# A change to a kernel

A Trainium2 kernel in Tile. Each change is traced through the code before it is run; then its result is given, and at the end why.

## The inputs

From the reference program:

~~~python
kernel_name = 'mk_perceiver_d1_seqx_r2_97bf9a'
~~~

The reference program's inputs, by name, type and shape:

~~~text
x: float32 [4, 128, 512]
ctx_1024: float32 [4, 2048, 512]
fside_BxS2_0: float32 [4, 2048]
mask_BxS2_bk0: bool [4, 2048]
L0_xattn_Wq_w: float32 [512, 512]
L0_xattn_Wq_b: float32 [512]
L0_xattn_Wkv_w: float32 [1024, 512]
L0_xattn_Wkv_b: float32 [1024]
L0_xattn_out_w: float32 [512, 512]
L0_xattn_out_b: float32 [512]
L0_attn_Wq: float32 [512, 512]
L0_attn_bq: float32 [512]
L0_attn_Wk: float32 [512, 512]
L0_attn_bk: float32 [512]
L0_attn_Wv: float32 [512, 512]
L0_attn_bv: float32 [512]
L0_attn_Wo: float32 [512, 512]
L0_attn_bo: float32 [512]
L0_ffn_gate_w: float32 [512, 8]
L0_ffn_w1: float32 [8, 512, 2048]
L0_ffn_w2: float32 [8, 2048, 512]
~~~

## The kernel

This version passes the check below. Parts that the changes do not touch are left out, as marked.

~~~python
from contextlib import ExitStack
import concourse.bass as bass
import concourse.tile as tile
from concourse import mybir
from concourse._compat import with_exitstack
from concourse.masks import make_identity
F32 = mybir.dt.float32
BF16 = mybir.dt.bfloat16
I32 = mybir.dt.int32
U8 = mybir.dt.uint8
AF = mybir.ActivationFunctionType
ALU = mybir.AluOpType
AX = mybir.AxisListType
PSUM = bass.MemoryType.PSUM
P = 128
B, S, D = 4, 128, 512
SK = 2048
H, DH = 16, 32
NE, FF = 8, 2048
CAP = 32
C = D // P
KB = SK // 512
NB = SK // P
CAPS = (1, 2, 4, 4)
# ... lines 25 to 31 stand in the diff
MASKED = -3.0e38
FLOOR = -1.0e38
@with_exitstack
def perceiver_layer(
    ctx: ExitStack,
    tc: tile.TileContext,
    x,
    ctx_b,
    side,
    mask,
    xq_w,
    xk_w,
    xv_w,
    xo_w,
# ... lines 46 to 49 left out
    aq_w,
    ak_w,
    av_w,
    ao_w,
# ... lines 54 to 60 left out
    out,
):
    nc = tc.nc
    const = ctx.enter_context(tc.tile_pool(name="const", bufs=1))
    small = ctx.enter_context(tc.tile_pool(name="small", bufs=2))
    dram = ctx.enter_context(tc.tile_pool(name="dram", bufs=1, space=bass.MemoryType.DRAM))
    wpool = ctx.enter_context(tc.tile_pool(name="wpool", bufs=7))
# ... lines 68 to 76 stand in the diff
        nc.scalar.dma_start(out=t, in_=src)
        return t
    def rows(src, name):
        t = const.tile([P, D], F32, name=name)
        nc.scalar.dma_start(out=t, in_=src.partition_broadcast(P))
        return t
    def bank(tag, name, shape=None):
        return psum.tile(shape or [P, 512], F32, tag=tag, name=name, bufs=BANKS[tag])
    nblk = B * NB
    mask_sb = const.tile([nblk, P], U8, name="mask_sb")
# ... lines 87 to 95 stand in the diff
    nc.gpsimd.memset(ones, 1.0)
    def steps(name, n, row, per_row, per_col, value=1.0):
        t = pre.tile([nblk, B, n], F32, name=name)
        nc.gpsimd.affine_select(
            out=t, in_=ones[:nblk, : B * n].rearrange("p (b t) -> p b t", b=B),
            compare_op=ALU.is_ge, fill=0.0, base=row, pattern=[[per_col, B], [0, n]], channel_multiplier=per_row,
        )
        return t
    same = steps("same", NB, 0, 1, -NB)
    nc.gpsimd.affine_select(
        out=same, in_=same,
        compare_op=ALU.is_ge, fill=0.0, base=NB - 1, pattern=[[NB, B], [0, NB]], channel_multiplier=-1,
    )
    before = pre.tile([nblk, B, NB], F32, name="before")
    nc.gpsimd.affine_select(
        out=before, in_=same,
        compare_op=ALU.is_ge, fill=0.0, base=-1, pattern=[[NB, B], [1, NB]], channel_multiplier=-1,
    )
    from_b = pre.tile([nblk, B - 1], F32, name="from_b")
    nc.gpsimd.affine_select(
        out=from_b, in_=ones[:nblk, : B - 1],
        compare_op=ALU.is_ge, fill=0.0, base=-NB, pattern=[[-NB, B - 1]], channel_multiplier=1,
    )
    batch = pre.tile([nblk, 1], F32, name="batch")
    nc.vector.tensor_reduce(batch, from_b, AX.X, ALU.add)
    scratch_i = pre.tile([P, 8, P], I32, name="scratch_i")
    nc.gpsimd.iota(scratch_i[:nblk, 0, :B], pattern=[[1, B]], base=0, channel_multiplier=0)
    for p in range(B):
        nc.gpsimd.iota(
            scratch_i[:nblk, 1, BASE[p] : BASE[p] + CAPS[p]], pattern=[[1, CAPS[p]]], base=16 * p + 1, channel_multiplier=0
# ... lines 126 to 128 left out
    codes = pre.tile([nblk, NS], F32, name="codes")
    nc.vector.tensor_copy(codes, scratch_i[:nblk, 1, :NS])
    nc.gpsimd.iota(scratch_i[:nblk, 2, :], pattern=[[0, P]], base=0, channel_multiplier=P)
    first = pre.tile([nblk, P], F32, name="first")
    nc.vector.tensor_copy(first, scratch_i[:nblk, 2, :])
    nc.gpsimd.iota(scratch_i[:, 3, :2], pattern=[[nblk, 2]], base=-nblk, channel_multiplier=1)
# ... lines 135 to 137 left out
    order = pre.tile([nblk, B], F32, name="order")
    nc.vector.tensor_scalar(order, each, batch, None, op0=ALU.subtract)
    first_x = pre.tile([nblk, P], F32, name="first_x")
    nc.vector.tensor_scalar(first_x, ones[:nblk, :], batch, P / NB, op0=ALU.mult, op1=ALU.mult)
# ... lines 142 to 144 left out
    nc.vector.tensor_scalar(own, each, batch, float(B), op0=ALU.is_equal, op1=ALU.mult)
    nsame = pre.tile([nblk, nblk], F32, name="nsame")
    nc.vector.tensor_scalar_mul(nsame, same.rearrange("p b t -> p (b t)"), -float(B))
    zeros = pre.tile([nblk, P], F32, name="zeros")
    nc.vector.memset(zeros, 0.0)
    pad = pre.tile([nblk + 1, P], F32, name="pad")
    nc.vector.memset(pad, MASKED)
    keyb_dram = dram.tile([nblk + 1, P], F32, name="keyb_dram")
    nc.gpsimd.dma_start(out=keyb_dram[nblk : nblk + 1, :], in_=pad[nblk : nblk + 1, :])
    mask_f = pre.tile([nblk, P], F32, name="mask_f")
# ... lines 155 to 165 stand in the diff
    more = pre.tile([nblk, B], F32, name="more")
    nc.vector.tensor_add(more, ps[:nblk, :B], order)
    fewer = pre.tile([nblk, B], F32, name="fewer")
    pos = pre.tile([nblk, 1], F32, name="pos")
    nc.vector.tensor_scalar(fewer, more, 0.0, None, op0=ALU.is_lt, op1=ALU.add, accum_out=pos)
    code = pre.tile([nblk, 1], F32, name="code")
    nc.vector.tensor_scalar(code, pos, 16.0, 1.0, op0=ALU.mult, op1=ALU.add)
    nc.vector.tensor_scalar(code, code, ps_rank[:nblk, :1], flag, op0=ALU.add, op1=ALU.mult)
    chosen = pre.tile([nblk, NS], F32, name="chosen")
    taken_n = pre.tile([nblk, 1], F32, name="taken_n")
# ... lines 176 to 187 stand in the diff
    )
    keyrow = const.tile([NS, 1], I32, name="keyrow")
    nc.vector.tensor_scalar(keyrow, ps[:NS, :1], float(nblk), None, op0=ALU.add)
    perm = const.tile([1, B], I32, name="perm")
    nc.vector.tensor_copy(perm, ps[:1, 8 : 8 + B])
    beyond = pre.tile([nblk, 1], F32, name="beyond")
    nc.vector.tensor_sub(beyond, flag, taken_n)
    ps = bank("mm", "ps_over")
    nc.tensor.matmul(
        ps[:, :1], lhsT=beyond.to_broadcast([nblk, P]), rhs=ones[:nblk, :1], start=True, stop=True
# ... lines 198 to 200 left out
    fits = const.tile([P, 1], F32, name="fits")
    nc.vector.tensor_scalar(fits, ps[:, :1], 0.0, None, op0=ALU.is_equal)
    nc.vector.copy_predicated(pad[:nblk, :], mask_sb, zeros)
    nc.vector.tensor_add(side_sb, side_sb, pad[:nblk, :])
    nc.scalar.dma_start(out=keyb_dram[:nblk, :], in_=side_sb)
    ident = const.tile([P, P], F32, name="ident")
    make_identity(nc, ident)
    nc.gpsimd.iota(scratch_i[:, 4, :CAP], pattern=[[1, CAP]], base=1, channel_multiplier=0)
    slot = const.tile([P, CAP], F32, name="slot")
    nc.vector.tensor_copy(slot, scratch_i[:, 4, :CAP])
    pre_pool.__exit__(None, None, None)
# ... lines 212 to 215 left out
    xq_bc = columns(xq_b, "xq_bc")
    xk_bc = columns(xk_b, "xk_bc")
    xk_bs = const.tile([P, C], F32, name="xk_bs")
    nc.scalar.mul(xk_bs, xk_bc, SCALE)
    xv_br = rows(xv_b, "xv_br")
    xo_br = rows(xo_b, "xo_br")
    def layer_norm(dst, src, name, pool=True):
        stats = small.tile([P, nc.vector.BN_STATS_DIM], F32, tag="stats", name=f"st_{name}")
        nc.vector.bn_stats(stats, src)
        mv = small.tile([P, nc.vector.BN_AGGR_DIM], F32, tag="mv", name=f"mv_{name}")
        nc.vector.bn_aggr(mv, stats)
        rstd = small.tile([P, 1], F32, tag="rstd", name=f"rs_{name}")
        if pool:
            nc.vector.tensor_scalar(rstd, mv[:, 1:2], LN_EPS, None, op0=ALU.add)
            nc.gpsimd.tensor_tensor(rstd, rstd, power, ALU.pow)
        else:
            nc.scalar.activation(rstd, mv[:, 1:2], AF.Sqrt, bias=eps)
            nc.vector.reciprocal(rstd, rstd)
# ... lines 234 to 244 stand in the diff
            nc.tensor.matmul(ps, lhsT=lhs(c), rhs=rhs(c), start=(c == 0), stop=(c == C - 1))
        return ps
    def normalized(att_t, av, total, c, name):
        inv0 = small.tile([P, 4], F32, tag="inv0", name=f"inv0_{name}")
        nc.vector.reciprocal(inv0, total)
        inv = small.tile([P, 4, DH], F32, tag="inv", name=f"inv_{name}")
        nc.vector.tensor_copy(inv, inv0.unsqueeze(2).to_broadcast([P, 4, DH]))
        nc.tensor.matmul(
            av[:, 1, :], lhsT=inv.rearrange("p r d -> p (r d)"), rhs=ident, start=True, stop=True
        )
# ... lines 255 to 293 stand in the diff
    )
    with tc.If(n_over > 0):
        with tc.tile_pool(name="la", bufs=1, side="right") as la:
            w_o = weight(xo_w, "w_o_l")
            xn_t = la.tile([P, C, S], F32, tag="xn_t", name="lxn_t")
            for b in range(B):
                xb = la.tile([P, D], F32, tag="xb", name=f"lxb_{b}")
                nc.sync.dma_start(out=xb, in_=x[b])
                xn = small.tile([P, D], F32, tag="xn", name=f"lxn_{b}")
                layer_norm(xn, xb, f"l{b}", pool=False)
                xn_t = la.tile([P, C, S], F32, tag="xn_t", name=f"lxn_t_{b}")
                transpose_rows(xn_t, xn, f"l{b}")
                qb = la.tile([P, C, S], F32, tag="qb", name=f"lqb_{b}")
                for c in range(C):
                    ps = bank("mm", f"lq_{b}_{c}", [P, P])
                    for i in range(C):
                        nc.tensor.matmul(
                            ps, lhsT=w_q[:, i, c * P : (c + 1) * P], rhs=xn_t[:, i, :],
                            start=(i == 0), stop=(i == C - 1),
                        )
                    nc.scalar.activation(qb[:, c, :], ps, AF.Identity, bias=xq_bc[:, c : c + 1])
                att_t = small.tile([P, C, S], F32, tag="att_t", name=f"latt_t_{b}")
                for c in range(C):
                    av = bank("av", f"lav_{b}_{c}", [P, 2, S])
                    total = small.tile([P, 4], F32, tag="total", name=f"ltotal_{b}_{c}")
                    cs = slice(c * P, (c + 1) * P)
                    kt = la.tile([P, SK], F32, tag="kt", name=f"lkt_{b}_{c}")
                    vs = la.tile([P, NB, P], F32, tag="vs", name=f"lvs_{b}_{c}")
                    for kb in range(KB):
                        cx = la.tile([P, 4, C * P], F32, tag="cx", name=f"lcx_{b}_{c}_{kb}")
                        j0 = (b * NB + kb * 4) * P
                        nc.sync.dma_start(
                            out=cx, in_=ctx_b[j0 : j0 + 4 * P, :].rearrange("(w p) f -> p w f", p=P)
# ... lines 327 to 330 left out
                        nc.scalar.activation(
                            kt[:, kb * 512 : (kb + 1) * 512], ps, AF.Identity,
                            bias=xk_bs[:, c : c + 1], scale=SCALE,
# ... lines 334 to 342 left out
                    for r in range(4):
                        rr = slice(r * DH, (r + 1) * DH)
                        n = f"{b}_{c}_{r}"
                        sc = la.tile([P, SK], F32, tag="sc", name=f"lsc_{n}")
                        top = small.tile([P, KB], F32, tag="ltop", name=f"ltop_{n}")
                        for kb in range(KB):
# ... lines 349 to 353 left out
                            bias = la.tile([P, 512], F32, tag="bias", name=f"lbias_{n}_{kb}")
                            j0 = b * NB + kb * 4
                            nc.sync.dma_start(
                                out=bias,
                                in_=keyb_dram[j0 : j0 + 4, :].rearrange("j k -> (j k)").partition_broadcast(P),
                            )
                            nc.vector.tensor_tensor_reduce(
                                out=sc[:, kb * 512 : (kb + 1) * 512], in0=ps, in1=bias, scale=1.0,
                                scalar=FLOOR, op0=ALU.add, op1=ALU.max, accum_out=top[:, kb : kb + 1],
                            )
                        ntop = small.tile([P, 1], F32, tag="lntop", name=f"lntop_{n}")
                        nc.vector.tensor_reduce(ntop, top, AX.X, ALU.max, negate=True)
                        nc.scalar.activation(sc, sc, AF.Exp, bias=ntop, accum_out=total[:, r : r + 1])
                        for kb in range(KB):
                            tp = bank("tr", f"ltp_{n}_{kb}", [P, 4, P])
                            for i in range(4):
                                k0 = (4 * kb + i) * P
                                nc.tensor.transpose(tp[:, i, :], sc[:, k0 : k0 + P], ident)
                            pt = la.tile([P, 4, P], F32, tag="pt", name=f"lpt_{n}_{kb}")
                            nc.vector.tensor_copy(pt, tp)
                            for i in range(4):
                                nc.tensor.matmul(
                                    av[rr, 0, :], lhsT=vs[:, 4 * kb + i, rr], rhs=pt[:, i, :],
                                    start=(kb == 0 and i == 0), stop=(kb == KB - 1 and i == 3),
                                )
                    normalized(att_t, av, total, c, f"l{b}_{c}")
                ps = project(lambda i: att_t[:, i, :], lambda i: w_o[:, i, :], f"lo{b}")
                res = la.tile([P, D], F32, tag="res", name=f"lres_{b}")
                nc.vector.tensor_copy(res, ps)
                nc.sync.dma_start(out=longer[b * S : (b + 1) * S, :], in_=res)
            for i in range(B):
                res = la.tile([P, D], F32, tag="res", name=f"lres2_{i}")
# ... lines 386 to 441 stand in the diff
            nc.vector.tensor_scalar_mul(ntop, top, -1.0)
            for r in range(4):
                for g in range(per):
                    nc.scalar.activation(
# ... lines 446 to 526 stand in the diff
                nc.tensor.matmul(
                    banks[r][:, c, :], lhsT=a_kt[rr, c, :], rhs=a_qt[rr, c, :], start=True, stop=True
# ... lines 529 to 569 stand in the diff
                gate, lhsT=xn_t[:, c, :], rhs=gw[:, c, :], start=(c == 0), stop=(c == C - 1)
            )
        ntop = small.tile([P, 1], F32, tag="g_top", name=f"g_top_{b}")
        nc.vector.tensor_reduce(ntop, gate, AX.X, ALU.max, negate=True)
        probs = small.tile([P, NE], F32, tag="g_prob", name=f"g_prob_{b}")
        total = small.tile([P, 1], F32, tag="g_total", name=f"g_total_{b}")
# ... lines 576 to 581 stand in the diff
        nc.vector.tensor_copy(left, tp[:NE, :])
        for n in range(CAP // 8):
            best = small.tile([NE, 8], F32, tag="best", name=f"best_{b}_{n}")
            nc.vector.max(best, left)
            nc.vector.match_replace(left, best, left, -1.0)
        taken = small.tile([NE, S], F32, tag="taken", name=f"taken_{b}")
        nc.vector.tensor_scalar(taken, left, 0.0, None, op0=ALU.is_lt)
# ... lines 589 to 594 stand in the diff
        nc.vector.tensor_copy(place, tp[:, :NE])
        pick = small.tile([P, NE, CAP], F32, tag="pick", name=f"pick_{b}")
        nc.vector.tensor_tensor(
            pick,
            place.unsqueeze(2).to_broadcast([P, NE, CAP]),
            slot.unsqueeze(1).to_broadcast([P, NE, CAP]),
            ALU.is_equal,
        )
# ... lines 603 to 610 stand in the diff
                    ps[:, i, :, :], lhsT=xn[:, c * P : (c + 1) * P], rhs=pick, start=True, stop=True
                )
            cc = slice(2 * half, 2 * half + 2)
            if half == 0:
# ... lines 615 to 639 stand in the diff
        return t
    def expert_weights(e):
# ... lines 642 to 655 stand in the diff
        for i in range(4):
            nc.tensor.transpose(
# ... lines 658 to 672 stand in the diff
            for i in range(4):
                for c in range(C):
                    nc.tensor.matmul(
                        ph[:, i, :],
                        lhsT=first_w[f][:, c, i * P : (i + 1) * P],
                        rhs=xin_t[:, c, e, :, :],
# ... lines 679 to 682 left out
        py = pf.tile([P, D], F32, tag="py", name=f"py_{e}")
        for f in range(FF // P):
            nc.tensor.matmul(
                py,
                lhsT=hid[:, f, :],
                rhs=second_w[f // 4][:, f % 4, :],
                start=(f == 0),
                stop=(f == FF // P - 1),
            )
        ys = fa.tile([P, D], F32, tag="ys", name=f"ys_{e}")
        nc.vector.tensor_copy(ys, py)
        for b in range(B):
            bs = slice(b * CAP, (b + 1) * CAP)
# ... lines 696 to 708 stand in the diff
        fin = fa.tile([P, D], F32, tag="fin", name=f"fin_{b}", bufs=B)
        nc.vector.tensor_add(fin, xs[:, b, :], half_o)
        nc.sync.dma_start(out=out[bass.ds(home[b], 1), :, :].rearrange("o t d -> (o t) d"), in_=fin)
def kernel(**inputs):
    import numpy as np
    import concourse.bacc as bacc
    from concourse.bass_utils import run_bass_kernel_spmd
# ... lines 716 to 719 left out
    laid = {
        "x": a["x"],
        "ctx_b": a["ctx_1024"].reshape(B, NB, P, C, P).transpose(0, 1, 4, 3, 2).reshape(B * NB * P, C * P),
        "side": a["fside_BxS2_0"],
        "mask": a["mask_BxS2_bk0"],
        "xq_w": a["L0_xattn_Wq_w"].T,
        "xk_w": wkv[:D].T,
        "xv_w": wkv[D:].T,
        "xo_w": a["L0_xattn_out_w"].T,
        "xq_b": cols(a["L0_xattn_Wq_b"]),
        "xk_b": cols(bkv[:D]),
        "xv_b": bkv[D:],
        "xo_b": a["L0_xattn_out_b"],
        "aq_w": a["L0_attn_Wq"].T,
        "ak_w": a["L0_attn_Wk"].T,
        "av_w": a["L0_attn_Wv"].T,
        "ao_w": a["L0_attn_Wo"].T,
# ... lines 737 to 746 left out
    for name, v in laid.items():
        v = np.ascontiguousarray(v)
        arrays[f"in_{name}"] = v
        args.append(
            nc.dram_tensor(f"in_{name}", v.shape, mybir.dt.from_np(v.dtype), kind="ExternalInput").ap()
        )
    args.append(nc.dram_tensor("out_0", (B, S, D), F32, kind="ExternalOutput").ap())
# ... lines 754 to 757 left out
~~~

## The check

Each version is built for the chip and then run in the instruction-level simulator with its race detector on. The run must end, and the outputs must be finite and agree with the reference within bounds. A version can fail by a data race, a semaphore race, a deadlock, NaN or inf, wrong values, a read of memory that it has not written, or a refusal by the build. The simulator fills memory that was never written with NaN and refuses most reads of bytes that still belong to an earlier tile. Tile gives a tile its slot at its first write; tiles of one tag take their slots in the order in which the code first writes them, while other ready work may be reordered; a deadlock over slots is found when the kernel is built.

## Change 1, to the kernel above

~~~diff
--- before.py
+++ after.py
@@ -25,7 +25,7 @@
 BASE = (0, 1, 3, 7)
 GROUPS = ((0, 3), (3, 4), (7, 4))
 NS = sum(CAPS)
-BANKS = {"mm": 5, "tr": 2, "av": 1}
+BANKS = {"s0": 1, "s1": 1, "s2": 1, "s3": 1, "mm": 1, "tr": 2, "av": 1}
 LN_EPS = 1e-5
 LO, HI = 1e-7, 1.0 - 1e-7
 SCALE = DH**-0.5
@@ -68,9 +68,12 @@
     moe = ctx.enter_context(tc.tile_pool(name="moe", bufs=1))
     psum_pool = tc.tile_pool(name="psum", bufs=1, space=PSUM)
     psum = psum_pool.__enter__()
-    def weight(src, name):
+    def weight(src, name, after=None):
         t = wpool.tile([P, C, D], F32, tag="w", name=name)
-        nc.sync.dma_start(out=t, in_=src.rearrange("(c p) o -> p c o", p=P))
+        load = nc.sync.dma_start(out=t, in_=src.rearrange("(c p) o -> p c o", p=P))
+        if after is not None:
+            order_only = mybir.DependencyInfo(mybir.DependencyClass.NoSync, mybir.DependencyReason.SCHED_ONLY)
+            tc.add_manual_dep(load.ins, after.ins.name, order_only, reason="buffers in order")
         return t
     def columns(src, name):
         t = const.tile([P, C], F32, name=name)
@@ -87,9 +90,12 @@
     side_sb = const.tile([nblk, P], F32, name="side_sb")
     nc.scalar.dma_start(out=mask_sb, in_=mask.rearrange("b (j k) -> (b j) k", k=P))
     nc.scalar.dma_start(out=side_sb, in_=side.rearrange("b (j k) -> (b j) k", k=P))
+    x_in = wpool.tile([P, B, D], F32, tag="w", name="x_in")
+    for b in range(B):
+        nc.sync.dma_start(out=x_in[:, b, :], in_=x[b])
+    w_q = weight(xq_w, "w_q")
     w_k = weight(xk_w, "w_k")
     w_v = weight(xv_w, "w_v")
-    w_q = weight(xq_w, "w_q")
     pre_pool = tc.tile_pool(name="pre", bufs=1)
     pre = pre_pool.__enter__()
     ones = const.tile([P, P], F32, name="ones")
@@ -155,11 +161,11 @@
     nc.vector.tensor_copy(mask_f, mask_sb)
     flag = pre.tile([nblk, 1], F32, name="flag")
     nc.vector.tensor_reduce(flag, mask_f, AX.X, ALU.max)
-    ps = bank("mm", "ps_counts")
+    ps = bank("s0", "ps_counts")
     flags = flag.to_broadcast([nblk, nblk])
     nc.tensor.matmul(ps[:nblk, :B], lhsT=flags, rhs=own, start=True, stop=False)
     nc.tensor.matmul(ps[:nblk, :B], lhsT=nsame, rhs=flag.to_broadcast([nblk, B]), start=False, stop=True)
-    ps_rank = bank("mm", "ps_rank")
+    ps_rank = bank("s1", "ps_rank")
     nc.tensor.matmul(
         ps_rank[:nblk, :1], lhsT=before.rearrange("p b t -> p (b t)"), rhs=flag, start=True, stop=True
     )
@@ -176,12 +182,12 @@
     nc.vector.tensor_scalar(chosen, codes, code, None, op0=ALU.is_equal, op1=ALU.add, accum_out=taken_n)
     at = pre.tile([nblk, B], F32, name="at")
     nc.vector.tensor_scalar(at, each, pos, None, op0=ALU.is_equal)
-    ps = bank("mm", "ps_block")
+    ps = bank("s2", "ps_block")
     nc.tensor.matmul(ps[:, :NS], lhsT=first, rhs=chosen, start=True, stop=True)
     nc.tensor.matmul(ps[:, NS : NS + B], lhsT=first_x, rhs=at, start=True, stop=True)
     block = const.tile([P, NS + B], I32, name="block")
     nc.vector.tensor_scalar(block, ps[:, : NS + B], part, None, op0=ALU.add)
-    ps = bank("mm", "ps_keyrow")
+    ps = bank("s3", "ps_keyrow")
     nc.tensor.matmul(ps[:NS, :1], lhsT=chosen, rhs=past[:nblk, 0:1], start=True, stop=True)
     nc.tensor.matmul(
         ps[:1, 8 : 8 + B], lhsT=batch16, rhs=at, start=True, stop=True
@@ -234,11 +240,11 @@
         nc.vector.tensor_scalar(
             dst, src, mv[:, 0:1], rstd, op0=ALU.subtract, op1=ALU.mult
         )
-    def transpose_rows(dst, src, name):
+    def transpose_rows(dst, src, name, copy=nc.vector.tensor_copy):
         pt = bank("tr", f"tp_{name}", [P, C, P])
         for c in range(C):
             nc.tensor.transpose(pt[:, c, :], src[:, c * P : (c + 1) * P], ident)
-        nc.vector.tensor_copy(dst, pt)
+        copy(dst, pt)
     def project(lhs, rhs, name, tag="mm"):
         ps = bank(tag, f"ps_{name}", [P, D])
         for c in range(C):
@@ -255,39 +261,70 @@
         inv_t = small.tile([P, S], F32, tag="inv_t", name=f"inv_t_{name}")
         nc.scalar.copy(inv_t, av[:, 1, :])
         nc.vector.tensor_mul(att_t[:, c, :], av[:, 0, :], inv_t)
-    def queries(n):
-        xnt = wpool.tile([P, C, B * S], F32, tag="w", name=f"xnt{n}")
-        for i in range(B):
-            xn = small.tile([P, D], F32, tag="xn", name=f"xn{n}_{i}")
-            layer_norm(xn, xs[:, i, :], f"x{n}{i}", pool=False)
-            transpose_rows(xnt[:, :, i * S : (i + 1) * S], xn, f"x{n}{i}")
-        qt = wpool.tile([P, C, B * S], F32, tag="w", name=f"qt{n}")
+    rotation = ["s0", "s1", "s2", "s3", "mm"]
+    def spare():
+        rotation.append(rotation.pop(0))
+        return rotation[-1]
+    def queries():
+        xnt = wpool.tile([P, C, B * S], F32, tag="w", name="xnt")
+        for b in range(B):
+            xn = small.tile([P, D], F32, tag="xn", name=f"xn_{b}")
+            layer_norm(xn, x_in[:, b, :], f"x{b}", pool=False)
+            transpose_rows(xnt[:, :, b * S : (b + 1) * S], xn, f"x{b}", nc.scalar.copy)
+        qt = wpool.tile([P, C, B, S], F32, tag="w", name="qt")
         for c in range(C):
-            ps = project(
-                lambda i: w_q[:, i, c * P : (c + 1) * P], lambda i: xnt[:, i, :], f"q{n}{c}"
+            ps = project(lambda i: w_q[:, i, c * P : (c + 1) * P], lambda i: xnt[:, i, :], f"q{c}", spare())
+            nc.scalar.activation(
+                qt[:, c, :, :].rearrange("p b t -> p (b t)"), ps, AF.Identity, bias=xq_bc[:, c : c + 1]
             )
-            nc.scalar.activation(qt[:, c, :], ps, AF.Identity, bias=xq_bc[:, c : c + 1])
-        return qt
+            nc.sync.dma_start(
+                out=q_dram.rearrange("(b p) (c t) -> p b c t", p=P, t=S)[:, :, c, :], in_=qt[:, c, :, :]
+            )
+    class Clock:
+        t = 0.0
+    def always():
+        return True
+    def pe(cost):
+        Clock.t += cost
+        return Clock.t
+    def run(stages):
+        live = [[s, 0.0, always] for s in stages]
+        while live:
+            able = [e for e in live if e[2]()]
+            assert able, "every stage waits for another"
+            now = [e for e in able if e[1] <= Clock.t]
+            e = now[0] if now else min(able, key=lambda e: e[1])
+            Clock.t = max(Clock.t, e[1])
+            try:
+                e[1], e[2] = next(e[0])
+            except StopIteration:
+                live.remove(e)
     cross_stack = ExitStack()
-    cxs = [wpool.tile([P, n, C * P], F32, tag="w", name=f"cx_{g}") for g, (_, n) in enumerate(GROUPS)]
+    cxs = []
+    q_dram = dram.tile([B * P, C * S], F32, name="q_dram")
     xs = const.tile([P, B, D], F32, name="xs")
     keyc_sb = const.tile([NS, P], F32, name="keyc_sb")
     keyc_dram = dram.tile([NS, P], F32, name="keyc_dram")
     def fetch(out, src, idx):
-        nc.gpsimd.indirect_dma_start(
+        return nc.gpsimd.indirect_dma_start(
             out=out, out_offset=None, in_=src, in_offset=bass.IndirectOffsetOnAxis(ap=idx, axis=0)
         )
     def fetch_blocks(g):
         base, n = GROUPS[g]
+        cxs.append(wpool.tile([P, n, C * P], F32, tag="w", name=f"cx_{g}"))
         for w in range(n):
-            fetch(cxs[g][:, w, :], ctx_b, block[:, base + w : base + w + 1])
+            last = fetch(cxs[g][:, w, :], ctx_b, block[:, base + w : base + w + 1])
+        return last
     fetch_blocks(0)
+    home = [
+        nc.values_load(
+            perm[0:1, b : b + 1], engines=[mybir.EngineType.SP], min_val=0, max_val=B - 1,
+            skip_runtime_bounds_check_because="one of the batches",
+        )
+        for b in range(B)
+    ]
     for i in range(B):
-        fetch(xs[:, i, :], x.rearrange("b t d -> (b t) d"), block[:, NS + i : NS + i + 1])
-    fetch_blocks(1)
-    fetch_blocks(2)
-    fetch(keyc_sb, keyb_dram, keyrow)
-    nc.scalar.dma_start(out=keyc_dram, in_=keyc_sb)
+        nc.sync.dma_start(out=xs[:, i, :], in_=x[bass.ds(home[i], 1), :, :].rearrange("o t d -> (o t) d"))
     longer = dram.tile([B * S, D], F32, name="longer")
     n_over = nc.values_load(
         over[0:1, 0:1], min_val=0, max_val=nblk, skip_runtime_bounds_check_because="a count of blocks"
@@ -386,56 +423,78 @@
                 fetch(res, longer, block[:, NS + i : NS + i + 1])
                 nc.vector.tensor_add(xs[:, i, :], xs[:, i, :], res)
     xa = cross_stack.enter_context(tc.tile_pool(name="xa", bufs=2, side="right"))
-    kts, vts = {}, {}
-    def keys_values(g):
+    order = tc.manual_schedule(engines={mybir.EngineType.PE})
+    order.__enter__()
+    queries()
+    fetch_blocks(1)
+    fetch(keyc_sb, keyb_dram, keyrow)
+    nc.scalar.dma_start(out=keyc_dram, in_=keyc_sb)
+    qg = wpool.tile([P, B, C * S], F32, tag="w", name="qg")
+    for i in range(B):
+        fetch(qg[:, i, :], q_dram, block[:, NS + i : NS + i + 1])
+        nc.gpsimd.tensor_add(xs[:, i, :], xs[:, i, :], xo_br)
+    last_blocks = fetch_blocks(2)
+    kts, vts, done = {}, {}, {}
+    def keys_values(g, what, tag):
         base, n = GROUPS[g]
         cx = cxs[g]
-        for c in range(C):
-            ps = bank("mm", f"k{g}_{c}", [P, n, P])
+        for j in range(C if what == "k" else n):
+            if g == 2:
+                yield 0.0, lambda: ("scores" if what == "k" else "sums", 2) in done
+            ps = bank(tag(), f"{what}{g}_{j}")
+            out = ps[:, : n * P].rearrange("p (w k) -> p w k", k=P) if what == "k" else ps
             for k in range(C):
-                nc.tensor.matmul(
-                    ps, lhsT=w_k[:, k, c * P : (c + 1) * P], rhs=cx[:, :, k * P : (k + 1) * P],
-                    start=(k == 0), stop=(k == C - 1),
+                if what == "k":
+                    lhs, rhs = w_k[:, k, j * P : (j + 1) * P], cx[:, :, k * P : (k + 1) * P]
+                else:
+                    lhs, rhs = cx[:, j, k * P : (k + 1) * P], w_v[:, k, :]
+                nc.tensor.matmul(out, lhsT=lhs, rhs=rhs, start=(k == 0), stop=(k == C - 1))
+                if k < C - 1:
+                    yield pe(0.85), always
+            if what == "k":
+                kt = xa.tile([P, n, P], F32, tag="kt", name=f"kt_{g}_{j}", bufs=8)
+                nc.scalar.activation(kt, out, AF.Identity, bias=xk_bs[:, j : j + 1], scale=SCALE)
+                for w in range(n):
+                    kts[base + w, j] = kt, w
+            else:
+                vt = xa.tile([P, D], F32, tag="vt", name=f"vt_{g}_{j}", bufs=8)
+                nc.vector.tensor_add(vt, ps, xv_br)
+                vts[base + j] = vt
+            yield pe(0.85) + (1.1 if tag is mm else 0.0), always
+    def mm():
+        return "mm"
+    def cross():
+        steps = [(i, st) for i in range(B) for st in range(CAPS[i])]
+        scores, free, att = {}, [], {}
+        def start(m):
+            i, st = steps[m]
+            n, base = CAPS[i], BASE[i]
+            per, keys = C // n, n * P
+            if st == 0:
+                keyb = xa.tile([P, n * P], F32, tag="keyb", name=f"keyb_{i}")
+                nc.scalar.dma_start(
+                    out=keyb,
+                    in_=keyc_dram[base : base + n, :].rearrange("j k -> (j k)").partition_broadcast(P),
                 )
-            kt = xa.tile([P, n, P], F32, tag="kt", name=f"kt_{g}_{c}", bufs=7)
-            nc.scalar.activation(kt, ps, AF.Identity, bias=xk_bs[:, c : c + 1], scale=SCALE)
-            for w in range(n):
-                kts[base + w, c] = kt, w
-        for w in range(n):
-            ps = project(lambda k: cx[:, w, k * P : (k + 1) * P], lambda k: w_v[:, k, :], f"v{g}_{w}")
-            vt = xa.tile([P, D], F32, tag="vt", name=f"vt_{g}_{w}", bufs=7)
-            nc.vector.tensor_add(vt, ps, xv_br)
-            vts[base + w] = vt
-    class Cross:
-        def __init__(self, i):
-            self.i, self.n, self.base = i, CAPS[i], BASE[i]
-            self.per = C // self.n
-            self.keyb = xa.tile([P, self.n * P], F32, tag="keyb", name=f"keyb_{i}")
-            nc.scalar.dma_start(
-                out=self.keyb,
-                in_=keyc_dram[self.base : self.base + self.n, :].rearrange("j k -> (j k)").partition_broadcast(P),
-            )
-            self.att_t = small.tile([P, C, S], F32, tag="att_t", name=f"att_t_{i}")
-        def step(self, st):
-            i, n, per = self.i, self.n, self.per
-            keys = n * P
+                att[i] = keyb, small.tile([P, C, S], F32, tag="att_t", name=f"att_t_{i}")
+            keyb = att[i][0]
             sc = [xa.tile([P, per, keys], F32, tag="sc", name=f"sc_{i}_{st}_{r}", bufs=8) for r in range(4)]
             top = small.tile([P, 4, per], F32, tag=f"top{per}", name=f"top_{i}_{st}")
             total = small.tile([P, per, 4], F32, tag=f"total{per}", name=f"total_{i}_{st}")
-            banks = [bank("mm", f"s_{i}_{st}_{r}", [P, per, keys]) for r in range(4)]
+            banks = [bank(f"s{r}", f"s_{i}_{st}_{r}", [P, per, keys]) for r in range(4)]
             for g in range(per):
                 c = st * per + g
-                kt, w0 = kts[self.base, c]
+                kt, w0 = kts[base, c]
                 for r in range(4):
                     rr = slice(r * DH, (r + 1) * DH)
                     nc.tensor.matmul(
-                        banks[r][:, g, :], lhsT=qt[rr, c, i * S : (i + 1) * S],
+                        banks[r][:, g, :], lhsT=qg[rr, i, c * S : (c + 1) * S],
                         rhs=kt[rr, w0 : w0 + n, :].rearrange("p w k -> p (w k)"), start=True, stop=True,
                     )
             for r in range(4):
                 for g in range(per):
                     nc.vector.tensor_tensor_reduce(
-                        out=sc[r][:, g, :], in0=banks[r][:, g, :], in1=self.keyb, scale=1.0, scalar=FLOOR,
+                        out=sc[r][:, g, :], in0=banks[r][:, g, :], in1=keyb, scale=1.0, scalar=FLOOR,
                         op0=ALU.add, op1=ALU.max, accum_out=top[:, r, g : g + 1],
                     )
             ntop = small.tile([P, 4, per], F32, tag=f"ntop{per}", name=f"ntop_{i}_{st}")
@@ -446,81 +505,125 @@
                         sc[r][:, g, :], sc[r][:, g, :], AF.Exp, bias=ntop[:, r, g : g + 1],
                         accum_out=total[:, g, r : r + 1],
                     )
-            for g in range(per):
-                c = st * per + g
-                av = bank("av", f"av_{i}_{c}", [P, 2, S])
-                for w in range(n):
+            end = pe(1.1)
+            done["scores", m] = end
+            scores[m] = sc, total, end + 6.5
+            return end + 3.8
+        def keys_there(m):
+            i, st = steps[m]
+            per = C // CAPS[i]
+            return lambda: all((BASE[i] + CAPS[i] - 1, st * per + g) in kts for g in range(per))
+        yield 0.0, keys_there(0)
+        s_free = start(0)
+        for m, (i, st) in enumerate(steps):
+            n, base = CAPS[i], BASE[i]
+            per = C // n
+            sc, total, ready = scores.pop(m)
+            if m + 1 < len(steps):
+                yield s_free, keys_there(m + 1)
+                s_free = start(m + 1)
+            parts = [(g, w) for g in range(per) for w in range(n)]
+            turned = {}
+            avs = {}
+            for k in range(len(parts) + 1):
+                if k < len(parts):
+                    g, w = parts[k]
+                    c = st * per + g
+                    yield (ready if k == 0 else turned[k - 2][1] if k > 1 else 0.0), always
                     tp = bank("tr", f"tp_{i}_{c}_{w}", [P, 4, P])
                     for r in range(4):
                         nc.tensor.transpose(tp[:, r, :], sc[r][:, g, w * P : (w + 1) * P], ident)
                     pt = xa.tile([P, 4, P], F32, tag="pt", name=f"pt_{i}_{c}_{w}", bufs=3)
-                    if (w + c) % 2 == 0:
+                    if k % 2 == 0:
                         nc.vector.tensor_copy(pt, tp)
                     else:
                         nc.scalar.copy(pt, tp)
+                    turned[k] = pt, pe(0.55) + 1.1
+                if k > 0:
+                    g, w = parts[k - 1]
+                    c = st * per + g
+                    pt, there = turned[k - 1]
+                    yield there, lambda: base + w in vts
+                    if w == 0:
+                        avs[g] = bank("av", f"av_{i}_{c}", [P, 2, S])
+                    av = avs[g]
                     for r in range(4):
                         h = 4 * c + r
                         nc.tensor.matmul(
                             av[r * DH : (r + 1) * DH, 0, :],
-                            lhsT=vts[self.base + w][:, h * DH : (h + 1) * DH], rhs=pt[:, r, :],
+                            lhsT=vts[base + w][:, h * DH : (h + 1) * DH], rhs=pt[:, r, :],
                             start=(w == 0), stop=(w == n - 1),
                         )
-                normalized(self.att_t, av, total[:, g, :], c, f"{i}_{c}")
-        def finish(self):
-            i = self.i
-            ps = project(lambda k: self.att_t[:, k, :], lambda k: w_o[:, k, :], f"o{i}")
-            nc.vector.scalar_tensor_tensor(
-                xs[:, i, :], ps, fits[:, 0:1], xs[:, i, :], op0=ALU.mult, op1=ALU.add
-            )
-    def cross(i):
-        t = Cross(i)
-        for st in range(t.n):
-            t.step(st)
-        t.finish()
+                    pe(0.35)
+                    if w == n - 1:
+                        normalized(att[i][1], av, total[:, g, :], c, f"{i}_{c}")
+                        pe(0.2)
+            done["sums", m] = Clock.t
+            if st == n - 1:
+                yield Clock.t + 1.5, always
+                att_t = att[i][1]
+                ps = bank("tr", f"ps_o{i}")
+                for k in range(C):
+                    nc.tensor.matmul(ps, lhsT=att_t[:, k, :], rhs=w_o[:, k, :], start=(k == 0), stop=(k == C - 1))
+                nc.vector.scalar_tensor_tensor(
+                    xs[:, i, :], ps, fits[:, 0:1], xs[:, i, :], op0=ALU.mult, op1=ALU.add
+                )
+                done["cross", i] = pe(3.4)
     sa = tc.tile_pool(name="sa", bufs=1)
     sap = sa.__enter__()
     aq_bc = columns(aq_b, "aq_bc")
     ak_bc = columns(ak_b, "ak_bc")
     av_br = rows(av_b, "av_br")
     ao_br = rows(ao_b, "ao_br")
-    def clamp_nan(dst, y, name, scale=None):
-        num = sap.tile([P, D], F32, tag="num", name=f"num_{name}", bufs=1)
-        nc.vector.tensor_tensor(num, y, y, ALU.is_equal)
-        low = sap.tile([P, D], F32, tag="low", name=f"low_{name}", bufs=1)
-        if scale is None:
-            nc.vector.tensor_scalar_max(low, y, LO)
-        else:
-            nc.vector.tensor_scalar(low, y, scale, LO, op0=ALU.mult, op1=ALU.max)
-        nc.vector.scalar_tensor_tensor(dst, low, HI, num, op0=ALU.min, op1=ALU.mult)
-    def self_attention(b):
+    def self_attention(b, tags):
+        yield 0.0, lambda: ("cross", b) in done
+        yield done["cross", b] + 4.0, always
         a_wq, a_wk, a_wv, a_wo = late
         xn = small.tile([P, D], F32, tag="xn", name=f"a_xn_{b}")
         layer_norm(xn, xs[:, b, :], f"a{b}")
         xt = sap.tile([P, C, S], F32, tag="xt", name=f"a_xt_{b}", bufs=2)
-        transpose_rows(xt, xn, f"a{b}")
+        transpose_rows(xt, xn, f"a{b}", nc.scalar.copy)
+        yield pe(0.6) + 1.0, always
+        num = small.tile([P, S], F32, tag="num", name=f"num_{b}")
+        nc.vector.tensor_tensor(num, xt[:, 0, :], xt[:, 0, :], ALU.is_equal)
+        floor = small.tile([P, 1], F32, tag="floor", name=f"floor_{b}")
+        nc.vector.tensor_scalar(floor, xn[:, 0:1], xn[:, 0:1], LO, op0=ALU.is_equal, op1=ALU.mult)
+        roof = small.tile([P, 1], F32, tag="roof", name=f"roof_{b}")
+        nc.vector.tensor_scalar(roof, xn[:, 0:1], xn[:, 0:1], HI, op0=ALU.is_equal, op1=ALU.mult)
         made = []
         for w, bias, scale, what in ((a_wq, aq_bc, SCALE, "q"), (a_wk, ak_bc, None, "k")):
-            ps = bank("mm", f"ps_a{what}{b}", [P, C, S])
+            ps = bank(tags[what], f"ps_a{what}{b}", [P, C, S])
             for c in range(C):
                 for i in range(C):
                     nc.tensor.matmul(
                         ps[:, c, :], lhsT=w[:, i, c * P : (c + 1) * P], rhs=xt[:, i, :],
                         start=(i == 0), stop=(i == C - 1),
                     )
-            y = sap.tile([P, C, S], F32, tag="y", name=f"y_{what}{b}", bufs=2)
+                pe(0.85)
+                if c < C - 1:
+                    yield Clock.t, always
+            y = sap.tile([P, C, S], F32, tag=f"{what}t", name=f"a_{what}t_{b}", bufs=2)
             nc.vector.tensor_add(y, ps, bias.unsqueeze(2).to_broadcast([P, C, S]))
-            dst = sap.tile([P, C, S], F32, tag=f"{what}t", name=f"a_{what}t_{b}", bufs=2)
-            clamp_nan(
-                dst.rearrange("p c t -> p (c t)"), y.rearrange("p c t -> p (c t)"), f"{what}{b}", scale
+            if scale is None:
+                nc.vector.tensor_scalar_max(y, y, LO)
+            else:
+                nc.vector.tensor_scalar(y, y, scale, LO, op0=ALU.mult, op1=ALU.max)
+            nc.vector.scalar_tensor_tensor(
+                y, y, HI, num.unsqueeze(1).to_broadcast([P, C, S]), op0=ALU.min, op1=ALU.mult
             )
-            made.append(dst)
+            made.append(y)
+            yield Clock.t + (1.0 if tags["q"] == "mm" else 0.0), always
         a_qt, a_kt = made
-        ps = project(lambda i: xt[:, i, :], lambda i: a_wv[:, i, :], f"av{b}")
-        y = sap.tile([P, D], F32, tag="y", name=f"y_v{b}", bufs=2)
-        nc.vector.tensor_add(y, ps, av_br)
+        ps = bank(tags["v"], f"ps_av{b}")
+        for i in range(C):
+            nc.tensor.matmul(ps, lhsT=xt[:, i, :], rhs=a_wv[:, i, :], start=(i == 0), stop=(i == C - 1))
+            if i < C - 1:
+                yield pe(0.85), always
         vs = sap.tile([P, D], F32, tag="vs", name=f"a_v_{b}", bufs=2)
-        clamp_nan(vs, y, f"v{b}")
-        banks = [bank("mm", f"a_s_{b}_{r}", [P, C, S]) for r in range(4)]
+        nc.vector.tensor_add(vs, ps, av_br)
+        nc.vector.tensor_scalar(vs, vs, floor, roof, op0=ALU.max, op1=ALU.min)
+        yield pe(0.85), always
+        banks = [bank(f"s{r}", f"a_s_{b}_{r}", [P, C, S]) for r in range(4)]
         for c in range(C):
             for r in range(4):
                 rr = slice(r * DH, (r + 1) * DH)
@@ -529,41 +632,51 @@
                 )
         pr = []
         for r in range(4):
-            p = sap.tile([P, C, S], F32, tag="pr", name=f"a_pr_{b}_{r}", bufs=5)
+            p = sap.tile([P, C, S], F32, tag="pr", name=f"a_pr_{b}_{r}", bufs=6)
             nc.vector.tensor_scalar(p, banks[r], LO, HI, op0=ALU.max, op1=ALU.min)
             nc.scalar.activation(p, p, AF.Exp)
             pr.append(p)
         att_t = small.tile([P, C, S], F32, tag="att_t", name=f"a_att_t_{b}")
+        yield pe(1.1) + 4.2, always
         for c in range(C):
-            av = bank("av", f"a_av_{b}_{c}", [P, 2, S])
+            av = bank(tags["av"][c], f"a_av_{b}_{c}", [P, 2, S])
+            for r in range(4):
+                h = 4 * c + r
+                nc.tensor.matmul(
+                    av[r * DH : (r + 1) * DH, 1, :], lhsT=ones[:, :DH], rhs=pr[r][:, c, :], start=True, stop=True
+                )
             for r in range(4):
                 h = 4 * c + r
                 nc.tensor.matmul(
                     av[r * DH : (r + 1) * DH, 0, :], lhsT=vs[:, h * DH : (h + 1) * DH], rhs=pr[r][:, c, :],
                     start=True, stop=True,
                 )
-            for r in range(4):
-                nc.tensor.matmul(
-                    av[r * DH : (r + 1) * DH, 1, :], lhsT=ones[:, :DH], rhs=pr[r][:, c, :], start=True, stop=True
-                )
             inv = small.tile([P, S], F32, tag="inv_t", name=f"a_inv_{b}_{c}")
             nc.vector.reciprocal(inv, av[:, 1, :])
             nc.vector.tensor_mul(att_t[:, c, :], av[:, 0, :], inv)
-        nc.vector.tensor_scalar(att_t, att_t, LO, HI, op0=ALU.max, op1=ALU.min)
-        ps = project(lambda i: att_t[:, i, :], lambda i: a_wo[:, i, :], f"ao{b}")
+            nc.vector.tensor_scalar(att_t[:, c, :], att_t[:, c, :], LO, HI, op0=ALU.max, op1=ALU.min)
+            yield pe(0.7) + 1.8, always
+        ps = bank(tags["o"], f"ps_ao{b}")
+        for i in range(C):
+            nc.tensor.matmul(ps, lhsT=att_t[:, i, :], rhs=a_wo[:, i, :], start=(i == 0), stop=(i == C - 1))
+            if i < C - 1:
+                yield pe(0.85), always
         y = sap.tile([P, D], F32, tag="y", name=f"y_o{b}", bufs=2)
         nc.vector.tensor_add(y, ps, ao_br)
-        clamp_nan(y, y, f"o{b}")
+        nc.vector.tensor_scalar(y, y, LO, HI, op0=ALU.max, op1=ALU.min)
         nc.vector.tensor_add(xs[:, b, :], xs[:, b, :], y)
+        yield pe(0.85) + 4.5, always
+        yield from route(b, tags)
     gw = const.tile([P, C, NE], F32, name="gw")
     nc.scalar.dma_start(out=gw, in_=gate_w)
     xin_t = moe.tile([P, C, NE, B, CAP], F32, name="xin_t")
     back = moe.tile([P, NE, B, CAP], F32, name="back")
-    def route(b):
+    def route(b, tags):
         xn = small.tile([P, D], F32, tag="xn", name=f"f_xn_{b}")
         layer_norm(xn, xs[:, b, :], f"f{b}")
         xn_t = sap.tile([P, C, P], F32, tag="xt", name=f"f_xn_t_{b}", bufs=2)
-        transpose_rows(xn_t, xn, f"f{b}")
+        transpose_rows(xn_t, xn, f"f{b}", nc.scalar.copy)
+        yield pe(0.6) + 1.0, always
         gate = bank("tr", f"gate_{b}", [P, NE])
         for c in range(C):
             nc.tensor.matmul(
@@ -576,6 +689,7 @@
         nc.scalar.activation(probs, gate, AF.Exp, bias=ntop, accum_out=total)
         nc.vector.reciprocal(total, total)
         nc.vector.tensor_scalar_mul(probs, probs, total)
+        yield pe(0.6) + 2.4, always
         tp = bank("tr", f"gp_tp_{b}", [P, P])
         nc.tensor.transpose(tp[:NE, :], probs, ident)
         left = small.tile([NE, S], F32, tag="left", name=f"left_{b}")
@@ -589,6 +703,7 @@
         count = small.tile([NE, S], F32, tag="count", name=f"count_{b}")
         nc.vector.tensor_tensor_scan(count, ones[:NE, :], taken, 0.0, ALU.mult, ALU.add)
         nc.vector.tensor_mul(count, count, taken)
+        yield pe(0.2) + 4.8, always
         tp = bank("tr", f"gs_tp_{b}", [P, P])
         nc.tensor.transpose(tp[:, :NE], count, ident[:NE, :NE])
         place = small.tile([P, NE], F32, tag="place", name=f"place_{b}")
@@ -603,8 +718,9 @@
         nc.gpsimd.tensor_mul(
             back[:, :, b, :], pick, probs.unsqueeze(2).to_broadcast([P, NE, CAP])
         )
+        yield pe(0.2) + 1.0, always
         for half in range(2):
-            ps = bank("mm", f"xin_{b}_{half}", [P, 2, NE, CAP])
+            ps = bank(tags["x"][half], f"xin_{b}_{half}", [P, 2, NE, CAP])
             for i in range(2):
                 c = 2 * half + i
                 nc.tensor.matmul(
@@ -615,25 +731,11 @@
                 nc.vector.tensor_copy(xin_t[:, cc, :, b, :], ps)
             else:
                 nc.scalar.copy(xin_t[:, cc, :, b, :], ps)
-    keys_values(0)
-    keys_values(1)
-    qt = queries("")
-    w_o = weight(xo_w, "w_o")
-    for i in range(B):
-        nc.gpsimd.tensor_add(xs[:, i, :], xs[:, i, :], xo_br)
-    late = [weight(w, f"a_w{n}") for n, w in enumerate((aq_w, ak_w, av_w, ao_w))]
-    cross(0)
-    cross(1)
-    keys_values(2)
-    cross(2)
-    self_attention(0)
-    cross(3)
-    cross_stack.close()
-    fw = ctx.enter_context(tc.tile_pool(name="fw", bufs=7, side="right", reuse_waits="tile"))
+            yield pe(0.9), always
     quarters = []
     def quarter(src, name):
         n = len(quarters)
-        home, tag = (wpool, "w") if n // 7 % 2 else (fw, "fw")
+        home, tag = (wpool, "w") if n // 7 % 2 else (fw[0], "fw")
         t = home.tile([P, C, 512], F32, tag=tag, name=name)
         nc.sync.dma_start(out=t, in_=src.rearrange("(c p) f -> p c f", p=P))
         quarters.append(t)
@@ -642,14 +744,31 @@
         first_w = [quarter(w1[e, :, f * 512 : (f + 1) * 512], f"w1_{e}_{f}") for f in range(4)]
         second_w = [quarter(w2[e, f * 512 : (f + 1) * 512, :], f"w2_{e}_{f}") for f in range(4)]
         return first_w, second_w
-    ahead = expert_weights(0)
-    self_attention(1)
-    route(0)
-    self_attention(2)
-    route(1)
-    self_attention(3)
-    route(2)
-    route(3)
+    w_o = weight(xo_w, "w_o", after=last_blocks)
+    late = [weight(w, f"a_w{n}", after=last_blocks) for n, w in enumerate((aq_w, ak_w, av_w, ao_w))]
+    inside = {"q": "mm", "k": "mm", "v": "mm", "av": ["av"] * 4, "o": "mm", "x": ["mm", "mm"]}
+    outside = [
+        {"q": "s0", "k": "s1", "v": "s2", "av": ["av", "s3", "av", "s3"], "o": "mm", "x": ["mm", "s3"]},
+        {"q": "s0", "k": "s1", "v": "s2", "av": ["mm", "s2", "mm", "s2"], "o": "s0", "x": ["s1", "s2"]},
+    ]
+    def attention():
+        yield from cross()
+        cross_stack.close()
+        fw.append(ctx.enter_context(tc.tile_pool(name="fw", bufs=7, side="right", reuse_waits="tile")))
+        ahead.append(expert_weights(0))
+    def one_by_one(*stages):
+        for s in stages:
+            yield from s
+    run([one_by_one(keys_values(0, "k", spare), keys_values(0, "v", spare), keys_values(1, "k", spare))])
+    ahead, fw = [], []
+    run([
+        attention(),
+        one_by_one(keys_values(1, "v", mm), keys_values(2, "k", mm), keys_values(2, "v", mm)),
+        self_attention(0, inside),
+        self_attention(1, inside),
+        self_attention(2, outside[0]),
+        self_attention(3, outside[1]),
+    ])
     back_t = moe.tile([P, NE, S], F32, name="back_t")
     for half in range(2):
         tp = bank("tr", f"back_tp_{half}", [P, 4, S])
@@ -658,15 +777,16 @@
                 tp[:, i, :], back[:, 4 * half + i, :, :].rearrange("p b s -> p (b s)"), ident
             )
         nc.vector.tensor_copy(back_t[:, 4 * half : 4 * half + 4, :], tp)
+    order.__exit__(None, None, None)
     sa.__exit__(None, None, None)
     psum_pool.__exit__(None, None, None)
     fa = ctx.enter_context(tc.tile_pool(name="fa", bufs=2))
     pf = ctx.enter_context(tc.tile_pool(name="pf", bufs=2, space=PSUM))
     outs = [pf.tile([P, D], F32, tag=f"out{b}", name=f"out_{b}", bufs=1) for b in range(B)]
     for e in range(NE):
-        first_w, second_w = ahead
+        first_w, second_w = ahead.pop()
         if e + 1 < NE:
-            ahead = expert_weights(e + 1)
+            ahead.append(expert_weights(e + 1))
         hid = fa.tile([P, FF // P, P], F32, tag="hid", name=f"hid_{e}")
         for f in range(4):
             ph = pf.tile([P, 4, P], F32, tag="ph", name=f"ph_{e}_{f}")
@@ -696,13 +816,6 @@
             nc.tensor.matmul(
                 outs[b], lhsT=back_t[bs, e, :], rhs=ys[bs, :], start=(e == 0), stop=(e == NE - 1)
             )
-    home = [
-        nc.values_load(
-            perm[0:1, b : b + 1], engines=[mybir.EngineType.SP], min_val=0, max_val=B - 1,
-            skip_runtime_bounds_check_because="one of the batches",
-        )
-        for b in range(B)
-    ]
     for b in range(B):
         half_o = fa.tile([P, D], BF16, tag="half_o", name=f"half_o_{b}", bufs=B)
         nc.scalar.copy(half_o, outs[b])
~~~

### Trace

1. The hunks in order.
- BANKS: "mm" goes from 5 slots to 1, and new tags s0..s3 get one bank each; "tr" 2 and "av" 1 stay.
- `weight` gains a NoSync edge.
- `x_in` joins tag "w", and `w_q` moves up.
- Four setup matmul outputs move to s0..s3.
- `transpose_rows` takes a copy engine.
- `queries` writes `q_dram`; `spare`, `Clock`, `run` and `fetch_blocks` change or appear; `home` is read early; `xs` is loaded on SP.
- `manual_schedule` on PE opens. `qg` is gathered. `keys_values` and `cross` become generators.
- `self_attention` and `route` become generators with tag maps, and the clamps change.
- Expert weights are fetched through `fw[0]` and `ahead`. The final `home` block is removed.

2. PSUM total: s0..s3 4, mm 1, tr 2, av 1, which is 8 banks of 2 KiB. `[P, C, S]` fp32 is 2 KiB, one bank. The count closes at exactly 8.

3. Setup. `ps_rank` (s1) and `ps_counts` (s0) are live together in different banks. `ps_over` still uses mm alone. These close.

4. Slots of "w" (7). First writes: x_in, w_q, w_k, w_v, cx_0, w_o_l (inside the If), xnt, qt, cx_1, qg, cx_2, w_o, a_w0..3. qt takes the slot freed by w_o_l or x_in. cx_1 takes one of x_in's kind, qg and cx_2 follow w_q, xnt and qt, whose readers are all earlier in the code. At w_o the live ones are w_k, w_v, cx_0, cx_1, qg, cx_2, w_o = 7. a_w0 needs cx_0 back (after V0), a_w1 needs cx_1 (after V1), a_w2 needs w_k (after K2), and a_w3 needs V2 finished. So self-attention 0's v projection must stand after K2 in PE order. This has to be kept in view.

5. New data paths. `q_dram` rows are b*128+p, with columns c*S+t; the store view `(b p) (c t) -> p b c t` matches. The gather uses `block[:, NS+i]`, the row index once used for x, so `qg[rr, i, c*S:...]` is the query tile of the permuted batch. `home[i]` reads `perm` as the final output did. The store precedes the gather in code on a Tile-tracked tile. The read is of written bytes, so this closes.

6. Clamps. For v, `floor = (xn==xn)*LO` and `roof = (xn==xn)*HI` are per token on partitions, matching vs rows. For q and k, `num` is per token on the free axis, broadcast over C. With a NaN-free row both are 1, giving plain LO/HI. Values close for finite data.

7. kt and vt, 8 buffers each. K0 and K1 fill 8 kt. K2 waits for `("scores", 2)`, step (1,1), the last reader of group 0's keys. V0 and V1 give 7 vt; V2 waits for `("sums", 2)`. These close.

8. Question: can two generators hold the single "mm" bank at once? The PE order is made by `run`: it picks `now[0]` in list order (A = attention, K = keys, S0, S1, ...). K yields `pe(0.85)` inside a group, so S0 never cuts into K's group. At a group's end K sleeps 1.1. S0 uses "mm" for q (`inside`) and yields `Clock.t` after each of the first three c of 0.85 each. So S0 started in K's 1.1 sleep would be cut after two chunks. Whether S0 ever starts then needs the clock.

9. First trips. First run: K0 13.6, V0 10.2, K1 13.6, so Clock = 37.4. A: start(0) ends 38.5, s_free 42.3, ready 45.0. K runs V1 j0, ending 41.9. A: start(1) at 42.3, ends 43.4. V1 j1 ends 50.65 in the gaps of step 0. Sums 0 end 51.2; K takes two V1 j2 chunks to 53.45; the output projection puts `done["cross",0]` = 56.85. S0's second gate is then 60.85.

10. Middle trips. Step 1 ends about 63.65 and V1 j2 about 63.1. Step 2 ends 70.45; V1 j3 ends 72.15. cross 1 is done at 75.55. For batch 2, each step gives K two gaps: one before sums 0, one before sums 2. K2 j0 ends 87.85, and K2 j1 ends 101.05 with wake-up 102.15. Steps 3 to 6 end at 82.15, 88.75, 95.35 and 101.95. At 101.95 A sleeps to 103.45 and K to 102.15, so S0 runs its transposes, 0.6, to 102.55, and asks for 103.55. No mm bank yet.

11. K2 j2 takes two chunks to 104.25. A projects batch 2 to 107.65, then start(8) ends 108.75. Step 7 turns two blocks to 109.85 and yields `there`; K takes j2's third chunk to 110.7. A's condition is `base + w in vts` with base 7. V2 has not begun, so A cannot run. K's fourth chunk ends j2 at 111.55 and K sleeps to 112.65.

12. At 111.55 the first ready stage in list order is S0 (103.55). It takes `bank(tags["q"], ...)`, tag mm, and writes c = 0 to 112.4, then c = 1 to 113.25. Now K (112.65) is ready and stands before S0. It resumes with `ps = bank(tag(), "k2_3")`, also mm, and issues its first matmul. S0's c = 2 and c = 3 matmuls into its own mm tile come later in PE order.

13. Does this depend on small errors in the clock? A cannot pass step 7 until V2 exists, and K still has K2 j3 and four V2 groups, each ended by a 1.1 sleep. S0's gate was long open, and its q needs four chunks of 0.85, 3.4 in total. Two chunks already overrun 1.1. A tie at 49.25 or 61.9 moves one K chunk but not this shape.

14. Consequence. "mm" has one slot. S0's q tile is released only after all four column blocks and the DVE add. K2 j3's first write needs that slot, and the remaining S0 matmuls stand behind it on PE, whose order `manual_schedule(engines={PE})` takes from the code. Neither can advance. The text of `manual_schedule` is not printed; its name and argument are what say that PE keeps code order.

15. Remaining places. "av" is held by cross across yields (sums 0 to sums n-1) and there are gaps before later sums, so an `inside` av step could fall there too. Likewise S0's v projection could precede V2, though a_w2 needs only K2. Both are later than step 12. SBUF: kt and vt add 4 KiB, pr 2 KiB, the small `num` 1 KiB, while old num/low give back 4 KiB; the total cannot be formed.

16. Weighing. Data paths, indices and the bank total close. The one fault followed to its end is the interleaving of S0's q bank with K2 j3's bank on the single mm slot, fixed when the kernel is built. The forecast is a slot deadlock found by the build; the uncertainty lies in the hand-run clock and in how strictly the manual schedule binds PE.

Verdict before the run: it deadlocks (chance of passing: 21 in 100).

### Result

The version deadlocked.

~~~text
DeadlockException: Deadlock detected!
Tile a_w2_7294 (needed by I-7295, InstDMACopy from kernel.py::73) is waiting for a slot of tag 'w' of pool 'wpool' (bufs=7); all of that tag's slots are held by a_w0_7290, a_w1_7292, cx_2_7260, qg_7243, w_k_83, w_o_7288, w_v_85.
Tile floor_2_8706 (needed by I-8707, InstTensorScalarPtr from kernel.py::590) is waiting for a slot of tag 'floor' of pool 'small' (bufs=2); all of that tag's slots are held by floor_0_8178, floor_1_8548.
Tile roof_2_8708 (needed by I-8709, InstTensorScalarPtr from kernel.py::592) is waiting for a slot of tag 'roof' of pool 'small' (bufs=2); all of that tag's slots are held by roof_0_8180, roof_1_8550.
Tile k2_3_8191 (needed by I-8192, InstMatmult from kernel.py::451) is waiting for a slot of tag 'mm' of pool 'psum' (bufs=1); all of that tag's slots are held by ps_aq0_8182.
If the tiles on a line above must be live at the same time, raise bufs= for their tag or give some of them another tag.
  line 867, in kernel: with tile.TileContext(nc) as tc:
~~~

## Trying a fix

Steps 12 and 14 found it: `k2_3_8191` waits for the one slot of `mm`, held by `ps_aq0_8182`. The lines on `a_w2_7294`, `floor_2_8706` and `roof_2_8708` wait behind it. Banks kept over a yield need holding; stages sharing two-slot tags need bounding.

~~~diff
--- before.py
+++ after.py
@@ -281,4 +281,7 @@
                 out=q_dram.rearrange("(b p) (c t) -> p b c t", p=P, t=S)[:, :, c, :], in_=qt[:, c, :, :]
             )
+    held = set()
+    def unheld(*names):
+        return lambda: not held.intersection(names)
     class Clock:
         t = 0.0
@@ -547,4 +550,5 @@
                     if w == 0:
                         avs[g] = bank("av", f"av_{i}_{c}", [P, 2, S])
+                        held.add("av")
                     av = avs[g]
                     for r in range(4):
@@ -558,4 +562,5 @@
                     if w == n - 1:
                         normalized(att[i][1], av, total[:, g, :], c, f"{i}_{c}")
+                        held.discard("av")
                         pe(0.2)
             done["sums", m] = Clock.t
@@ -577,5 +582,11 @@
     ao_br = rows(ao_b, "ao_br")
     def self_attention(b, tags):
-        yield 0.0, lambda: ("cross", b) in done
+        def admitted():
+            if ("cross", b) not in done or len(vts) < NS:
+                return False
+            if b < 2:
+                return b == 0 or ("self", 0) in done or ("cross", B - 1) in done
+            return ("cross", B - 1) in done and ("self", b - 2) in done
+        yield 0.0, admitted
         yield done["cross", b] + 4.0, always
         a_wq, a_wk, a_wv, a_wo = late
@@ -593,4 +604,6 @@
         made = []
         for w, bias, scale, what in ((a_wq, aq_bc, SCALE, "q"), (a_wk, ak_bc, None, "k")):
+            yield Clock.t, unheld(tags[what])
+            held.add(tags[what])
             ps = bank(tags[what], f"ps_a{what}{b}", [P, C, S])
             for c in range(C):
@@ -613,6 +626,9 @@
             )
             made.append(y)
+            held.discard(tags[what])
             yield Clock.t + (1.0 if tags["q"] == "mm" else 0.0), always
         a_qt, a_kt = made
+        yield Clock.t, unheld(tags["v"])
+        held.add(tags["v"])
         ps = bank(tags["v"], f"ps_av{b}")
         for i in range(C):
@@ -622,6 +638,9 @@
         vs = sap.tile([P, D], F32, tag="vs", name=f"a_v_{b}", bufs=2)
         nc.vector.tensor_add(vs, ps, av_br)
+        held.discard(tags["v"])
         nc.vector.tensor_scalar(vs, vs, floor, roof, op0=ALU.max, op1=ALU.min)
         yield pe(0.85), always
+        yield Clock.t, unheld("s0", "s1", "s2", "s3", "pr")
+        held.add("pr")
         banks = [bank(f"s{r}", f"a_s_{b}_{r}", [P, C, S]) for r in range(4)]
         for c in range(C):
@@ -640,4 +659,5 @@
         yield pe(1.1) + 4.2, always
         for c in range(C):
+            yield Clock.t, unheld(tags["av"][c])
             av = bank(tags["av"][c], f"a_av_{b}_{c}", [P, 2, S])
             for r in range(4):
@@ -657,4 +677,7 @@
             nc.vector.tensor_scalar(att_t[:, c, :], att_t[:, c, :], LO, HI, op0=ALU.max, op1=ALU.min)
             yield pe(0.7) + 1.8, always
+        held.discard("pr")
+        yield Clock.t, unheld(tags["o"])
+        held.add(tags["o"])
         ps = bank(tags["o"], f"ps_ao{b}")
         for i in range(C):
@@ -664,8 +687,10 @@
         y = sap.tile([P, D], F32, tag="y", name=f"y_o{b}", bufs=2)
         nc.vector.tensor_add(y, ps, ao_br)
+        held.discard(tags["o"])
         nc.vector.tensor_scalar(y, y, LO, HI, op0=ALU.max, op1=ALU.min)
         nc.vector.tensor_add(xs[:, b, :], xs[:, b, :], y)
         yield pe(0.85) + 4.5, always
         yield from route(b, tags)
+        done["self", b] = Clock.t
     gw = const.tile([P, C, NE], F32, name="gw")
     nc.scalar.dma_start(out=gw, in_=gate_w)
@@ -721,4 +746,5 @@
         yield pe(0.2) + 1.0, always
         for half in range(2):
+            yield Clock.t, unheld(tags["x"][half])
             ps = bank(tags["x"][half], f"xin_{b}_{half}", [P, 2, NE, CAP])
             for i in range(2):
~~~

Self-attention now starts only once all 11 `vts` exist, so no key or value group can cut its `mm` tile, and `w_k` and `w_v` have had their last readers. `held` guards banks kept over yields and the six `pr` slots; at most two stages share each two-slot tag. No tile is added. Holders of a bank never wait for another such bank, so `run` should not stall. An unseen order on another engine or the SBUF total could still fail it. Chance of passing: 72 in 100.

The patched version passed the check.

The pass confirms that the slot cycle is gone; the version was not run on a chip. The patch cures the fault for the check but adds more order than needed: `len(vts) < NS` also keeps batch 0's projections out of the gaps between key and value tiles. `keys_values` enters nothing in `held` and relies on that gate, so without it its tiles need the same guard. Batch 0's v and output projections would still have to follow K2 and V2, because `a_w2` and `a_w3` wait for slots of tag "w" (step 4). No run tested the `av`, `pr` or two-stage hunks alone.

## Why change 1 failed

PE work is emitted by `run`, which may switch generators at any `yield`. Under a fixed PE order, every matmul of a tile of a one-slot tag, and any PE work that its readers still need, must stand before the first matmul of the next tile of that tag. A reader on another engine may be emitted later if it can run by then. This follows from the slot rule in the check. Before the change "mm" had five slots, and `keys_values` and `self_attention` were plain functions called in turn, so neither could be cut.

On a chip. The build stops while the instructions are being ordered, so no program exists and nothing reaches a chip.

The trace in hindsight. The forecast was right, and steps 12 and 14 decided it. The clock of steps 9 to 12 recounts: 37.4, 56.85, 101.95, 111.55 and 113.25 all agree. Step 13 names ties at 49.25 and 61.9; a third stands at 68.7, and how floats break them was not run. Step 14 rested on the unprinted text of `manual_schedule`; the deadlock supports its reading that PE keeps code order. Step 15's doubt on "av" was not reached; the patched version guards it with `held.add("av")` in `cross` and `unheld(tags["av"][c])` in `self_attention`. Step 4's demand, batch 0's v projection after K2, is met there by `len(vts) < NS`.

To carry over. Where generators interleave matmuls under a fixed PE order and share a PSUM tag, list every yield between a tile's first matmul and the last PE work that the tile or its readers need. Check that the other generators cannot open more tiles of that tag there than it has slots left beside that tile, here none. A modelled delay such as 1.1 against 1.7 does not exclude it; this comes from the code and the message.
